# A change to a kernel

A Trainium2 kernel in raw Bass. Each change is traced through the code before it is run; then its result is given, and at the end why.

## The inputs

From the reference program:

~~~python
kernel_name = 'mk_adaln_d1_jaxref_r8_2c10f5'
~~~

The reference program's inputs, by name, type and shape:

~~~text
L0_attn_hidden_states: float32 [16, 256, 128]
L0_attn_Wq: float32 [256, 128]
L0_attn_Wk: float32 [256, 128]
L0_attn_Wv: float32 [128, 128]
L0_attn_Wo: float32 [128, 128]
L0_ffn_Ws: float32 [128, 8]
L0_ffn_bs: float32 [8]
L0_ffn_W1: float32 [8, 128, 512]
L0_ffn_b1: float32 [8, 512]
L0_ffn_W2: float32 [8, 512, 128]
L0_ffn_b2: float32 [8, 128]
L0_c: float32 [16, 128]
L0_wmod: float32 [128, 768]
~~~

## The kernel

This version passes the check below. Parts that the changes do not touch are left out, as marked.

~~~python
import concourse.bass as bass
from concourse import mybir
from contextlib import ExitStack
def adaln_block_kernel(
    nc: bass.Bass,
    x: bass.AP,
    wqk: bass.AP,
    wv: bass.AP,
    wo: bass.AP,
    ws: bass.AP,
    bs: bass.AP,
    w1: bass.AP,
# ... lines 13 to 18 left out
):
    fp32 = mybir.dt.float32
    bf16 = mybir.dt.bfloat16
    i32 = mybir.dt.int32
# ... lines 23 to 26 left out
    P = 128
    NTOK, D = x.shape
    NB = c.shape[0]
    SEQ = NTOK // NB
    NT = NTOK // P
# ... lines 32 to 38 left out
    BK = 64
    NE = ws.shape[1]
    F = w1.shape[2]
    FC = F // P
    CAP = NTOK // NE
    CT = CAP // P
# ... lines 45 to 50 stand in the diff
    COL3, COL0, COL1 = 0, 64, 320
    rows = nc.dram_tensor("token_rows", (NTOK, ROW), fp32).ap()
    modrow = nc.dram_tensor("mod_rows", (3, NB * D), fp32).ap()
    ctx = ExitStack()
    with ctx:
        def sb(name, shape, dt):
            return ctx.enter_context(nc.sbuf_tensor(name, shape, dt))
        def sem(name):
            return ctx.enter_context(nc.semaphore(name))
# ... lines 60 to 67 left out
        ident = sb("ident", [P, P], fp32)
        ones_f = sb("ones_f", [P, P], fp32)
# ... lines 70 to 87 left out
        area_f = area[:, :, :, :].rearrange("p a h t -> p (a h t)").bitcast(fp32)
        HALF = 2 * 16 * UTOK // 2
        wmod_sb = area_f[:, HALF:HALF + 6 * D]
        taken = [HALF + 6 * D]
        def small(n):
            at = taken[0]
            taken[0] += n * D
            v = area_f[0:NB, at:at + n * D]
# ... lines 96 to 106 stand in the diff
        g_sb = area_f[:, at:at + FC * CAP].rearrange("p (k s) -> p k s", k=FC)
        at += FC * CAP
        x_t = [area_f[:, at + n * CAP:at + (n + 1) * CAP] for n in range(2)]
        at += 2 * CAP
        o_b = area_f[:, at:at + CT * D].rearrange("p (j d) -> p j d", j=CT)
# ... lines 112 to 134 left out
        sh = sb("sh", [P, NE, NT], fp32)
        ex = sb("ex", [P, NE, NT], fp32)
        sm = sb("sm", [P, NT], fp32)
# ... lines 138 to 181 stand in the diff
        s_c = sem("cond_loaded")
        s_k0 = sem("consts_zeroed")
        s_const = sem("consts_ready")
# ... lines 185 to 236 left out
        s_cb = sem("routing_consts_ready")
        s_ci = sem("iota_ready")
        s_bias = sem("ffn_biases_loaded")
        s_blk = sem("quadrant_blocks_ready")
        s_r = sem("routing_vector_step")
        s_sh = sem("logits_shifted")
        s_ex = sem("exp_ready")
# ... lines 244 to 265 stand in the diff
        s_xt = sem("x_t_ready")
        s_h1 = sem("hidden_psum")
        s_g = sem("gelu_ready")
        s_op = sem("expert_psum")
# ... lines 270 to 277 stand in the diff
                return
            eng.wait_ge(s, v)
        def units(eng, unit):
            unit(0, 0, True, False)
            with eng.Fori(0, (UNITS - 2) // 2) as it:
# ... lines 283 to 290 left out
        def _(eng):
# ... lines 292 to 302 left out
            eng.dma_start(bs_sb[:, :], bs.unsqueeze(0).broadcast_to([P, NE])).then_inc(s_wa, 16)
# ... lines 304 to 313 left out
            for n, t in enumerate((ga_sb, cb_sb, sb_sb)):
                eng.dma_start(t[:, :, :].rearrange("p b d -> p (b d)"),
                              modrow[n, :].unsqueeze(0).broadcast_to([P, NB * D])).then_inc(s_bc, 16)
# ... lines 317 to 334 left out
            eng.wait_ge(s_cb, 2)
            def unit(u, par, first, last):
                if not first:
                    store_x1(u - 1, 0)
                if not last:
                    stacks(4 * u + 4, 1 - par, 0)
                if not first:
                    store_h2(u - 1, 0)
                    store_x1(u - 1, 1)
                if not last:
                    stacks(4 * u + 5, 1 - par, 1)
                if not first:
                    store_h2(u - 1, 1)
                if not last:
# ... lines 349 to 363 left out
        def _(eng):
            eng.sem_inc(s_x1, 1)
            eng.sem_inc(s_h2c, 1)
            nc.gpsimd.memset(ident[:, :], 0.0).then_inc(s_k0, 1)
            nc.gpsimd.memset(ones_f[:, :], 1.0)
# ... lines 369 to 371 left out
            nc.gpsimd.affine_select(out=ident[:, :], in_=ident[:, :], compare_op=ALU.not_equal, fill=1.0,
                                    base=0, pattern=[[-1, P]], channel_multiplier=1)
            nc.gpsimd.affine_select(out=mask[:, :, :], in_=mask[:, :, :], compare_op=ALU.is_ge, fill=0.0, base=0,
                                    pattern=[[0, 2], [1, BK]], channel_multiplier=-1).then_inc(s_const, 1)
            for p in range(2):
                nc.gpsimd.memset(v_bd[p][:, :, :, :], 0.0)
            nc.gpsimd.memset(csum[:, :], 0.0).then_inc(s_vz, 1)
            eng.dma_start(b1_sb[:, :, :], b1.rearrange("p (e k) -> p e k", e=NE)).then_inc(s_bias, 16)
# ... lines 380 to 406 stand in the diff
                alone(eng)
                nc.gpsimd.tensor_scalar(vare, mom[:, :, 1], EPS_LN, None, ALU.add).then_inc(s_ve, 1)
# ... lines 409 to 415 left out
            def low_part(n, buf):
                eng.wait_ge(s_p2, n + 1)
                nc.gpsimd.tensor_tensor(part[buf][2][:, :], resid[buf][:, :], part[buf][1][:, :], ALU.subtract)\
                    .then_inc(s_p3, 1)
            def residual_add(v, bb):
# ... lines 421 to 423 left out
                nc.gpsimd.tensor_tensor(x1[bb][:, :, :], gated[:, :, :], xall[:, bass.ds(t0, 2), :], ALU.add)\
                    .then_inc(s_x1, 1)
            def modulate2(v, bb):
# ... lines 427 to 430 left out
                nc.gpsimd.tensor_tensor(h2c[:, :, :], xn2[:, :, :],
                                        cb_sb[:, bass.ds(b, 1), :].broadcast_to([P, 2, D]), ALU.mult).then_inc(s_h2c, 1)
                eng.wait_ge(s_h2c, n + 2)
                nc.gpsimd.tensor_tensor(h2[bb][:, :, :], h2c[:, :, :],
                                        sb_sb[:, bass.ds(b, 1), :].broadcast_to([P, 2, D]), ALU.add).then_inc(s_h2, 1)
# ... lines 436 to 440 left out
            eng.dma_start(rows[:, D:2 * D].rearrange("(b n) d -> b n d", b=NB),
                          modout[:, 3, :].unsqueeze(1).broadcast_to([NB, SEQ, D])).then_inc(s_gbrow, 16)
# ... lines 443 to 445 left out
            def unit(u, par, first, last):
                if not first:
# ... lines 448 to 467 left out
            def gather(e):
                eng.wait_ge(s_idx, e + 1)
# ... lines 470 to 475 left out
            def scatter(e):
                eng.wait_ge(s_o, e + 1)
                if e:
                    eng.wait_ge(s_sc, 16 * CT * e)
# ... lines 480 to 495 left out
            eng.wait_ge(s_sc, 16 * CT * NE)
        @block.scalar
        def _(eng):
            eng.wait_ge(s_c, 16)
            nc.scalar.activation(c_exp[:, :], c_sb[:, :], ACT.Exp, scale=-1.0).then_inc(s_mod[0], 1)
            def high_part_of(u, gi):
# ... lines 502 to 504 left out
                nc.scalar.activation(part[gi % 2][0][:, :], ps[:, B_FR, :], ACT.Copy).then_inc(s_p1, 1)
            def middle_part(n, buf):
                eng.wait_ge(s_re, n + 1)
                nc.scalar.activation(part[buf][1][:, :], resid[buf][:, :], ACT.Copy).then_inc(s_p2, 1)
# ... lines 509 to 515 left out
            def v_even(u, par):
                eng.wait_ge(s_vp, u + 1)
                nc.scalar.activation(v_bd[par][0:BK, :, :, 0:HD].rearrange("p j r d -> p (j r) d"),
                                     ps[0:BK, B_FR, :].rearrange("p (a d) -> p a d", d=HD), ACT.Copy).then_inc(s_va, 1)
            def square(Q, sp, half):
                eng.wait_ge(s_scA, 2 * Q + half + 1)
                wait(eng, s_pv, Q - 1)
                nc.scalar.activation(wgt[sp][:, 2 * half:2 * half + 2, :], ps[:, 2 * half:2 * half + 2, :],
                                     ACT.Square, scale=0.25, bias=1.0).then_inc(s_sqA, 1)
            def square2(Q, sp):
                eng.wait_ge(s_scB, Q + 1)
                nc.scalar.activation(wgt2[sp][:, :, :], ps[:, B_S2, :].rearrange("p (c q) -> p c q", c=4),
                                     ACT.Square, scale=0.25, bias=1.0).then_inc(s_sqB, 1)
            def y_copy(v, bb):
                eng.wait_ge(s_ydp, 2 * v + bb + 1)
                nc.scalar.activation(y_d[:, :], ps[:, B_PO, 0:SEQ], ACT.Copy).then_inc(s_yd, 1)
            def h2_copy(v, bb):
                eng.wait_ge(s_h2p, 2 * v + bb + 1)
                nc.scalar.activation(h2_t[:, :], ps[:, B_PO, 0:SEQ], ACT.Copy).then_inc(s_h2t, 1)
# ... lines 535 to 544 left out
            def unit(u, par, first, last):
                for s in range(4):
                    Q = u * 4 + s
                    square(Q, s % 2, 0)
                    if (s == 0 and not first) or (s > 0 and not last):
                        middle_part(4 * u + s + 3, (s + 1) % 2)
                    if s >= 2 and not first:
                        h2_copy(u - 1, s - 2)
                    if s == 2 and not last:
# ... lines 554 to 556 left out
                    if s < 2 and not first:
                        y_copy(u - 1, s)
                    if s == 0 and not last:
                        modulate1(u + 1)
                    if not last:
# ... lines 562 to 566 left out
                h2_copy(UNITS - 1, bb)
            eng.wait_ge(s_cb, 2)
# ... lines 569 to 585 stand in the diff
                    eng.wait_ge(s_h1, FC * e + k + 1)
                    nc.scalar.activation(g_sb[:, k, :], ps[:, k, :], ACT.Gelu_apprx_tanh, bias=b1_sb[:, e, k:k + 1])\
                        .then_inc(s_g, 1)
        @block.vector
        def _(eng):
            eng.sem_inc(s_lg, 1)
            eng.wait_ge(s_mod[0], 1)
            nc.vector.tensor_scalar(c_den[:, :], c_exp[:, :], 1.0, None, ALU.add).then_inc(s_mod[1], 1)
# ... lines 594 to 596 left out
            nc.vector.tensor_tensor(c_silu[:, :], c_sb[:, :], c_sig[:, :], ALU.mult).then_inc(s_mod[3], 1)
# ... lines 598 to 606 left out
            def normalise1(u):
                eng.wait_ge(s_rs1, 1 if isinstance(u, int) and u == 0 else 2)
                wait(eng, s_htp, u)
                for t in range(UT):
                    k = nc.vector.tensor_scalar(xn1[:, t, :],
                                                xall[:, bass.ds(u * UT + t, 1), :].rearrange("p o d -> p (o d)"),
                                                mom1[:, bass.ds(u * UT + t, 1), 0:1].rearrange("p o d -> p (o d)"),
                                                rstd1[:, bass.ds(u * UT + t, 1)], ALU.subtract, ALU.mult)
                k.then_inc(s_xn1, 1)
            def residual(n, buf):
                eng.wait_ge(s_p1, n + 1)
                wait(eng, s_p3, n - 1)
                nc.vector.tensor_tensor(resid[buf][:, :], ps[:, B_FR, :], part[buf][0][:, :], ALU.subtract)\
# ... lines 620 to 624 left out
            def mask_half(Q, sp, half):
                eng.wait_ge(s_sqA, 2 * Q + half + 1)
                w = wgt[sp][:, 2 * half:2 * half + 2, :]
                m2 = mask[:, :, :].rearrange("p a q -> p (a q)").unsqueeze(1).broadcast_to([P, 2, 2 * BK])
# ... lines 629 to 632 left out
                nc.vector.scalar_tensor_tensor(d, d, 1.0, m1, ALU.add, ALU.mult).then_inc(s_mk, 1)
# ... lines 634 to 638 left out
            def y_out(Q, bb, qd):
# ... lines 640 to 642 left out
                nc.vector.tensor_tensor(y_t[:, bb, qd, :].rearrange("p (i q) -> p i q", i=4),
                                        ps[:, B_PV, 0:SEQ].rearrange("p (i q) -> p i q", i=4),
                                        csum[:, :].unsqueeze(2).broadcast_to([P, 4, BK]), ALU.add).then_inc(s_yt, 1)
# ... lines 646 to 683 left out
            def logits(v, bb):
                eng.wait_ge(s_lgp, 2 * v + bb + 1)
                nc.vector.tensor_tensor(lg[:, :, bass.ds(v * UT + 2 * bb, 2)],
                                        ps[:, B_PO, SEQ:SEQ + 2 * NE].rearrange("p (t e) -> p e t", t=2),
                                        bs_sb[:, :].unsqueeze(2).broadcast_to([P, NE, 2]), ALU.add).then_inc(s_lg, 1)
# ... lines 689 to 708 left out
            nc.vector.tensor_scalar(g_sign[:, :, :], g, 0.0, 2.0, ALU.is_ge, ALU.mult)
            nc.vector.scalar_tensor_tensor(g_mag[:, :, :], g, -1.0, g, ALU.mult, ALU.max).then_inc(s_mod[8], 1)
# ... lines 711 to 713 left out
            nc.vector.scalar_tensor_tensor(modout[:, 0:4:3, :], g_sign[:, :, :], 1.0, g_mag[:, :, :],
                                           ALU.subtract, ALU.mult)
            nc.vector.tensor_scalar(modout[:, 1, :], mod_sb[:, 4, :], 1.0, None, ALU.add)
# ... lines 717 to 726 left out
            def unit(u, par, first, last):
                for s in range(4):
                    Q = u * 4 + s
                    if s == 0 and not last:
                        normalise1(u + 1)
                    mask_half(Q, s % 2, 0)
                    if s < 2 and not first:
                        y_norm(u - 1, s)
                    if s in (1, 2) and not first:
                        moments2(u - 1, s - 1)
                    if s == 2 and not last:
# ... lines 738 to 740 left out
                    if s >= 2 and not first:
                        logits(u - 1, s - 2)
                    if s in (1, 2) and not first:
                        normalise2(u - 1, s - 1)
                    if not (first and s == 0):
                        y_out(Q - 1, (s - 1) % 2, ((s - 1) % 4) // 2)
                    if s < 2 and not first:
                        gate(u - 1, s)
# ... lines 749 to 758 stand in the diff
            gate(v, 0)
            y_norm(v, 1)
# ... lines 761 to 768 left out
            def link(ins):
                done[0] += 1
                ins.then_inc(s_r, 1)
                eng.wait_ge(s_r, done[0])
            eng.wait_ge(s_lg, 2 * UNITS + 1)
            link(nc.vector.tensor_reduce(mx[:, :], lg[:, :, :].rearrange("p e t -> p t e"), AX.X, ALU.max))
            nc.vector.tensor_tensor(sh[:, :, :], lg[:, :, :], mx[:, :].unsqueeze(1).broadcast_to([P, NE, NT]),
                                    ALU.subtract).then_inc(s_sh, 1)
            eng.wait_ge(s_ex, 1)
            link(nc.vector.tensor_reduce(sm[:, :], ex[:, :, :].rearrange("p e t -> p t e"), AX.X, ALU.add))
# ... lines 779 to 885 stand in the diff
            eng.wait_ge(s_bias, 32)
            x_copy(0)
            for e in range(NE):
# ... lines 889 to 893 left out
                nc.vector.tensor_tensor(o_b[:, :, :], ps[:, 4 + e % 2, :].rearrange("p (j d) -> p j d", j=CT),
                                        b2_sb[:, e:e + 1, :].broadcast_to([P, CT, D]), ALU.add).then_inc(s_ob, 1)
                eng.wait_ge(s_ob, e + 1)
                if e >= 2:
                    eng.wait_ge(s_sc, 16 * CT * (e - 1))
                g = xg[e % 4]
                for j in range(CT):
                    k = nc.vector.scalar_tensor_tensor(o_sb[e % 2][:, j, :], o_b[:, j, :],
                                                       g[:, j, 2 * D + e:2 * D + e + 1], g[:, j, D:2 * D],
                                                       ALU.mult, ALU.mult)
                k.then_inc(s_o, 1)
        @block.tensor
        def _(eng):
            mm = nc.tensor.matmul
            tr = nc.tensor.transpose
            def to_h_t(u):
                eng.wait_ge(s_xn1, u + 1)
                wait(eng, s_re, 4 * u)
                for t in range(UT):
                    k = tr(ps[:, B_FR, t * P:(t + 1) * P], xn1[:, t, :], ident[:, :])
                k.then_inc(s_htp, 1)
            def project(u, gi):
# ... lines 916 to 920 left out
                mm(ps[:, B_FR, :], wqk_sb[:, gi, :], h_t[:, :], start=True, stop=True).then_inc(s_qkp, 1)
            def project_v(u):
                eng.wait_ge(s_re, 4 * u + 2)
                for j in range(UTOK // BK):
                    for hh in range(2):
                        k = mm(ps[BK * hh:BK * hh + BK, B_FR, j * BK:(j + 1) * BK], h_t[:, j * BK:(j + 1) * BK],
# ... lines 927 to 998 left out
            tr(ps[:, 0, 0:NB], c_silu[:, :], ident[0:NB, 0:NB]).then_inc(s_mod[4], 1)
# ... lines 1000 to 1004 left out
            mm(ps[0:NB, 2, 0:256], c_t[:, :], wmod_sb[:, 512:768], start=True, stop=True).then_inc(s_mod[6], 1)
# ... lines 1006 to 1013 left out
            def unit(u, par, first, last):
                for s in range(4):
# ... lines 1016 to 1024 left out
                    if s < 2 and not first:
                        to_y_token(u - 1, s)
                    if s >= 2 and not first:
                        to_h2_t(u - 1, s - 2, 2 * u)
                    if s == 2 and not last:
# ... lines 1030 to 1032 left out
                    if s == 0 and not first:
                        weighted(Q - 1, 1 - par, 1, 1, 1)
                    if s < 2 and not first:
                        to_y_d(u - 1, s)
                    if s >= 2 and not first:
                        route(u - 1, s - 2)
                    if s == 0 and not last:
                        to_h_t(u + 1)
                    if s > 0 and not last:
# ... lines 1042 to 1044 left out
                    if s < 2 and not first:
                        project_out(u - 1, s)
                    if s == 0 and not last:
# ... lines 1048 to 1055 left out
                to_y_d(v, bb)
                project_out(v, bb)
            for bb in range(2):
# ... lines 1059 to 1094 stand in the diff
                    k = tr(ps[:, 6 + e % 2, j * P:(j + 1) * P], xg[e % 4][:, j, 0:D], ident[:, :])
                k.then_inc(s_xtp, 1)
            to_x_t(0)
            for e in range(NE):
                eng.wait_ge(s_xt, e + 1)
# ... lines 1100 to 1109 stand in the diff
                    for k in range(FC):
                        last = mm(ps[:, 4 + e % 2, j * P:(j + 1) * P], g_sb[:, k, j * P:(j + 1) * P], w2_sb[:, e, k, :],
                                  start=(k == 0), stop=(k == FC - 1))
                last.then_inc(s_op, 1)
# ... lines 1114 to 1142 left out
~~~

## The check

Each version is built for the chip and then run in the instruction-level simulator with its race detector on. The run must end, and the outputs must be finite and agree with the reference within bounds. A version can fail by a data race, a semaphore race, a deadlock, NaN or inf, wrong values, a read of memory that it has not written, or a refusal by the build. The simulator fills memory that was never written with NaN and refuses most reads of bytes that still belong to an earlier tile.

## Change 1, to the kernel above

~~~diff
--- before.py
+++ after.py
@@ -45,6 +45,9 @@
     EPS_LN = 1e-5
     EPS_DEN = 2e-12
     ROW = 2 * D + NE
+    NC = 8
+    NACT = 1024
+    SHIFTS = [27, 24, 21, 18, 15, 12, 9, 6, 3, 0]
     QPART = [0, 0, 0, 1, 1, 2]
     KPART = [0, 1, 2, 0, 1, 0]
     PARTS = [QPART, KPART, QPART, KPART]
@@ -96,11 +99,14 @@
             return v if n == 1 else v.rearrange("b (n d) -> b n d", n=n)
         c_sb, c_exp, c_den, c_sig, c_silu = (small(1) for _ in range(5))
         mod_sb, g_sign, g_mag, modout = small(6), small(2), small(2), small(4)
-        iota_i = area_f[:, taken[0]:taken[0] + 32 * NT].bitcast(i32)
+        iota_i = area_f[:, taken[0]:taken[0] + CT + CAP].bitcast(i32)
+        own2 = area_f[:, taken[0] + CT + CAP:taken[0] + CT + CAP + P].rearrange("p (h e c) -> p h e c", h=2, e=NE)
         area_b = area[:, :, :, :].rearrange("p a h t -> p (a h t)")
-        oh_lo = area_b[:, 0:NE * 32 * NT].rearrange("p (e v t) -> p e v t", e=NE, v=32)
-        at = NE * 32 * NT
-        oh_hi = area_b[:, at:2 * at].rearrange("p (e a v t) -> p e a v t", e=NE, a=2, v=16)
+        p_all = area_f[:, 0:NTOK // 2]
+        p_odd = area_f[:, NTOK // 2:NTOK // 2 + NACT]
+        pr_rep = area_f[:, NTOK:NTOK + NTOK // 2].rearrange("p (t e c) -> p t e c", t=NT, e=NE)
+        hits = area_b[:, 4 * NTOK - NTOK // 2:4 * NTOK]
+        signs = area_b[:, 3 * NTOK:3 * NTOK + NACT]
         xg = [area_f[:, HALF + n * CT * ROW:HALF + (n + 1) * CT * ROW].rearrange("p (j r) -> p j r", j=CT)
               for n in range(4)]
         at = HALF + 4 * CT * ROW
@@ -138,44 +144,39 @@
         rsm = sb("rsm", [P, NT], fp32)
         pr = sb("pr", [P, NE, NT], fp32)
         pr_te = sb("pr_te", [P, NT, NE], fp32)
-        p_t = sb("p_t", [P, 2, P], fp32)
-        hit = sb("hit", [P, 6, P], bf16)
-        cnt = sb("cnt", [P, 6], fp32)
-        blk = sb("blk", [P, P], fp32)
-        cand = sb("cand", [P, 2], fp32)
-        cand_low = sb("cand_low", [P, 2], fp32)
-        cand3 = sb("cand3", [P, 2, 3], fp32)
-        next3 = sb("next3", [P, 2, 3], fp32)
-        steps = sb("steps", [P, 2, 4], fp32)
-        next_steps = sb("next_steps", [P, 2, 4], fp32)
-        reached = sb("reached", [P, 2, 3], fp32)
-        steps_up = sb("steps_up", [P, 2], fp32)
-        upd = sb("upd", [P, 2], fp32)
-        thr_d = sb("thr_d", [P, 2, 4], fp32)
-        thr = sb("thr", [P, NE], fp32)
-        upper = sb("upper", [P, P], bf16)
-        ones_b = sb("ones_b", [P, P], bf16)
-        not_first = sb("not_first", [P, 2 * NE, NT], bf16)
-        iota_v = sb("iota_v", [P, 32, NT], bf16)
-        iota_t = sb("iota_t", [P, 16, NT], bf16)
-        iota_p = sb("iota_p", [P, 1], fp32)
-        pick = sb("pick", [P, 2, NE, NT], bf16)
-        seen = sb("seen", [P, 2, NE, NT], bf16)
-        seen_x = sb("seen_x", [P, 2, NE, NT], bf16)
-        cgt = sb("cgt", [P, NE], fp32)
-        pos = sb("pos", [P, 2, NE, NT], fp32)
-        pos_m = sb("pos_m", [P, NE, NT], fp32)
-        pos_i = sb("pos_i", [P, NE, NT], i32)
-        lo_i = sb("lo_i", [P, NE, NT], i32)
-        hi_i = sb("hi_i", [P, NE, NT], i32)
-        lo_b = sb("lo_b", [P, NE, NT], bf16)
-        hi_b = sb("hi_b", [P, NE, NT], bf16)
-        idx_p = sb("idx_p", [P, NE, 16], fp32)
-        idx_s = sb("idx_s", [P, NE, 16], i32)
+        cnt = sb("cnt", [P, 1], fp32)
+        cnt_s = sb("cnt_s", [P, 1], fp32)
+        reached = sb("reached", [P, NE * NC], fp32)
+        steps_up = sb("steps_up", [P, 1], fp32)
+        delta = sb("delta", [P, 1], i32)
+        next_base = sb("next_base", [P, 2], i32)
+        base = sb("base", [P, 2], i32)
+        digits = sb("digits", [P, len(SHIFTS)], i32)
+        part_i = sb("part_i", [P, 1], i32)
+        fold = sb("fold", [P, NE * NC], fp32)
+        fold_s = sb("fold_s", [P, NE * NC], fp32)
+        own = sb("own", [P, NE * NC], fp32)
+        sel = sb("sel", [P, NE], fp32)
+        thr_sel = sb("thr_sel", [P, NE], fp32)
+        blk32 = sb("blk32", [P, P], bf16)
+        before32 = sb("before32", [P, P], bf16)
+        upto = sb("upto", [P, P], bf16)
+        after = sb("after", [P, P], bf16)
+        slot = sb("slot", [P, CT], fp32)
+        slot_i = sb("slot_i", [P, CAP], mybir.dt.int16)
+        pick = sb("pick", [P, 2, 4, 2 * NT + 1], bf16)
+        pick_t = sb("pick_t", [P, 4, P], bf16)
+        n_tile = sb("n_tile", [P, 4], bf16)
+        first = sb("first", [P, 4], fp32)
+        begun = sb("begun", [P, 4, CAP], bf16)
+        low = sb("low", [P, P], bf16)
+        inside = sb("inside", [P, NE, CT], fp32)
+        tok_i = sb("tok_i", [P, NE, CT], i32)
         idx = sb("idx", [P, NE, CT], i32)
         o_sb = [sb(f"o_sb{n}", [P, CT, D], fp32) for n in range(2)]
         ps = ctx.enter_context(nc.psum_tensor("ps", [P, 8, 512], fp32))
         B_S2, B_PV, B_FR, B_PO = 4, 5, 6, 7
+        SLOT_BANK = [6, 0, 1, 2, 3, 7, 4, 5]
         s_x = sem("x_loaded")
         s_wa = sem("attention_weights_loaded")
         s_wf = sem("ffn_weights_loaded")
@@ -244,22 +245,29 @@
         s_pr = sem("probs_ready")
         s_pte = sem("probs_by_token")
         s_pro = sem("probs_stored")
-        s_ptp = sem("probs_t_psum")
-        s_cmp = sem("compared")
+        s_ptp = sem("probs_by_candidate_psum")
+        s_rep = [sem(f"probs_repeated_{n}") for n in ("first", "second")]
+        s_podd = sem("probs_odd_ready")
+        s_pall = sem("probs_second_half_ready")
+        s_pex = sem("probs_first_half_ready")
         s_cnt = sem("counted")
-        s_nxt = sem("next_candidates_ready")
-        s_low = sem("cand_low_ready")
-        s_upd = sem("update_ready")
-        s_cand = sem("cand_ready")
-        s_td = sem("threshold_spread")
+        s_cns = sem("signs_summed")
+        s_tot = sem("totals_psum")
+        s_rch = sem("reached_counted")
+        s_dl = sem("delta_ready")
+        s_bs = sem("base_ready")
+        s_ts = sem("threshold_selected")
         s_thp = sem("threshold_psum")
-        s_seen = sem("seen_ready")
-        s_posp = sem("positions_psum")
-        s_ohh = sem("high_one_hot_ready")
-        s_ohp = sem("high_one_hot_times_partition")
-        s_oh = sem("one_hots_ready")
-        s_ixp = sem("index_psum")
-        s_ixc = sem("index_copied")
+        s_pick = sem("picked")
+        s_ptk = sem("pick_t_psum")
+        s_nt = sem("tile_counts_ready")
+        s_pkt = sem("pick_t_ready")
+        s_fp = sem("first_psum")
+        s_first = sem("first_ready")
+        s_beg = sem("begun_ready")
+        s_sl = sem("slots_psum")
+        s_in = sem("inside_ready")
+        s_tok = sem("token_ready")
         s_idx = sem("index_ready")
         s_xg = [sem(f"gathered{n}") for n in range(4)]
         s_xtp = sem("x_t_psum")
@@ -270,8 +278,6 @@
         s_ob = sem("expert_biased")
         s_o = sem("expert_ready")
         s_sc = sem("scattered")
-        EXP_STEPS = [32, 16, 8, 4, 2, 1]
-        QUARTERINGS = 12
         NX = 4
         def wait(eng, s, v):
             if isinstance(v, int) and v <= 0:
@@ -380,27 +386,42 @@
             eng.dma_start(b2_sb[:, :, :].rearrange("p e d -> p (e d)"),
                           b2.rearrange("e d -> (e d)").unsqueeze(0).broadcast_to([P, NE * D])).then_inc(s_bias, 16)
             def routing_constants():
-                nc.gpsimd.memset(blk[:, :], 0.0)
-                nc.gpsimd.memset(upper[:, :], 1.0)
-                nc.gpsimd.memset(ones_b[:, :], 1.0)
-                nc.gpsimd.memset(not_first[:, :, :], 1.0).then_inc(s_cb, 1)
+                nc.gpsimd.memset(own2[:, :, :, :], 1.0)
+                nc.gpsimd.memset(blk32[:, :], 1.0)
+                nc.gpsimd.memset(upto[:, :], 1.0)
+                nc.gpsimd.memset(after[:, :], 1.0)
+                nc.gpsimd.memset(sel[:, :], 0.0)
+                nc.gpsimd.memset(pick[:, :, :, 0:1], 0.0)
+                nc.gpsimd.memset(pick_t[:, :, P - 1:P], 1.0).then_inc(s_cb, 1)
                 eng.wait_ge(s_cb, 1)
-                nc.gpsimd.memset(not_first[:, :, 0:1], 0.0)
-                nc.gpsimd.affine_select(out=upper[:, :], in_=upper[:, :], compare_op=ALU.is_gt, fill=0.0, base=0,
+                nc.gpsimd.affine_select(out=own2[:, :, :, :], in_=own2[:, :, :, :], compare_op=ALU.is_ge, fill=0.0,
+                                        base=0, pattern=[[-NE * NC, 2], [-NC, NE], [0, NC]], channel_multiplier=1)
+                nc.gpsimd.affine_select(out=blk32[:, :], in_=blk32[:, :], compare_op=ALU.is_ge, fill=0.0, base=0,
+                                        pattern=[[-32, 4], [0, 32]], channel_multiplier=1)
+                nc.gpsimd.affine_select(out=upto[:, :], in_=upto[:, :], compare_op=ALU.is_ge, fill=0.0, base=0,
                                         pattern=[[1, P]], channel_multiplier=-1)
-                nc.gpsimd.iota(iota_i[:, 0:1], pattern=[[0, 1]], base=0, channel_multiplier=1).then_inc(s_ci, 1)
+                nc.gpsimd.affine_select(out=after[:, :], in_=after[:, :], compare_op=ALU.is_gt, fill=0.0, base=0,
+                                        pattern=[[-1, P]], channel_multiplier=1)
+                nc.gpsimd.affine_select(out=sel[:, :], in_=sel[:, :], compare_op=ALU.not_equal, fill=1.0, base=0,
+                                        pattern=[[-NC, NE]], channel_multiplier=1)
+                nc.gpsimd.iota(part_i[:, :], pattern=[[0, 1]], base=0, channel_multiplier=1)
+                nc.gpsimd.iota(iota_i[:, 0:CT], pattern=[[P, CT]], base=0, channel_multiplier=1)
+                nc.gpsimd.iota(iota_i[:, CT:CT + CAP], pattern=[[1, CAP]], base=0, channel_multiplier=0).then_inc(s_ci, 1)
                 eng.wait_ge(s_ci, 1)
-                nc.gpsimd.tensor_copy(iota_p[:, :], iota_i[:, 0:1]).then_inc(s_ci, 1)
+                nc.gpsimd.affine_select(out=own2[:, :, :, :], in_=own2[:, :, :, :], compare_op=ALU.is_ge, fill=0.0,
+                                        base=NC - 1, pattern=[[NE * NC, 2], [NC, NE], [0, NC]], channel_multiplier=-1)
+                nc.gpsimd.affine_select(out=blk32[:, :], in_=blk32[:, :], compare_op=ALU.is_ge, fill=0.0, base=31,
+                                        pattern=[[32, 4], [0, 32]], channel_multiplier=-1)
+                nc.gpsimd.tensor_copy(slot[:, :], iota_i[:, 0:CT])
+                nc.gpsimd.tensor_copy(slot_i[:, :], iota_i[:, CT:CT + CAP]).then_inc(s_ci, 1)
                 eng.wait_ge(s_ci, 2)
-                nc.gpsimd.iota(iota_i, pattern=[[1, 32], [0, NT]], base=0, channel_multiplier=0).then_inc(s_ci, 1)
+                nc.gpsimd.tensor_tensor(own[:, :].rearrange("p (e c) -> p e c", e=NE), own2[:, 0, :, :], own2[:, 1, :, :],
+                                        ALU.add)
+                nc.gpsimd.tensor_tensor(fold[:, :], ident[:, 0:P // 2], ident[:, P // 2:P], ALU.add).then_inc(s_ci, 1)
                 eng.wait_ge(s_ci, 3)
-                nc.gpsimd.tensor_copy(iota_v[:, :, :].rearrange("p v t -> p (v t)"), iota_i).then_inc(s_ci, 1)
-                eng.wait_ge(s_ci, 4)
-                nc.gpsimd.iota(iota_i[:, 0:16 * NT], pattern=[[0, 16], [1, NT]], base=0, channel_multiplier=0)\
-                    .then_inc(s_ci, 1)
-                eng.wait_ge(s_ci, 5)
-                nc.gpsimd.tensor_copy(iota_t[:, :, :].rearrange("p v t -> p (v t)"), iota_i[:, 0:16 * NT])\
-                    .then_inc(s_cb, 1)
+                nc.gpsimd.tensor_scalar(fold_s[:, :], fold[:, :], -0.5, None, ALU.mult)
+                nc.gpsimd.affine_select(out=before32[:, :], in_=blk32[:, :], compare_op=ALU.is_gt, fill=0.0, base=0,
+                                        pattern=[[1, P]], channel_multiplier=-1).then_inc(s_cb, 1)
             def rstd(n, s_mo, s_ve, s_rs, mom, vare, rs):
                 cols = vare.shape[1]
                 eng.wait_ge(s_mo, n + 1)
@@ -569,17 +590,23 @@
             eng.wait_ge(s_sh, 1)
             nc.scalar.activation(ex[:, :, :], sh[:, :, :], ACT.Exp).then_inc(s_ex, 1)
             eng.wait_ge(s_pr, 1)
+            nc.scalar.activation(pr_rep[:, NT // 2:NT, :, :],
+                                 pr[:, :, NT // 2:NT].rearrange("p e t -> p t e").unsqueeze(3)
+                                 .broadcast_to([P, NT // 2, NE, NC]), ACT.Copy).then_inc(s_rep[1], 1)
             nc.scalar.activation(pr_te[:, :, :].rearrange("p t e -> p e t"), pr[:, :, :], ACT.Copy).then_inc(s_pte, 1)
-            for e in range(NE):
-                eng.wait_ge(s_ohh, e + 1)
-                nc.scalar.activation(oh_hi[:, e, 0, :, :].rearrange("p v t -> p (v t)"),
-                                     oh_hi[:, e, 1, :, :].rearrange("p v t -> p (v t)"), ACT.Copy,
-                                     scale=iota_p[:, 0:1]).then_inc(s_ohp, 1)
-            for g in range(2):
-                eng.wait_ge(s_ixp, g + 1)
-                nc.scalar.activation(idx_p[:, 4 * g:4 * g + 4, :],
-                                     ps[:, 4 + g, 0:P].rearrange("p (e a v) -> p e a v", e=4, a=2)[:, :, 0, :],
-                                     ACT.Copy).then_inc(s_ixc, 1)
+            for n in range(2, 4):
+                eng.wait_ge(s_ptp, n + 1)
+                nc.scalar.activation(p_all[:, 512 * n:512 * n + 512], ps[:, n, :], ACT.Copy).then_inc(s_pall, 1)
+            for n in range(len(SHIFTS) - 1):
+                eng.wait_ge(s_podd, 2)
+                eng.wait_ge(s_bs, n + 2)
+                nc.scalar.activation(signs, p_odd, ACT.Sign, scale=-1.0, bias=base[:, 1:2].bitcast(fp32),
+                                     accum_out=cnt_s[:, :]).then_inc(s_cns, 1)
+                if n < 2:
+                    nc.scalar.activation(p_all[:, 512 * n:512 * n + 512], ps[:, n, :], ACT.Copy).then_inc(s_pex, 1)
+            eng.wait_ge(s_nt, 1)
+            nc.scalar.activation(pick_t[:, :, 0:P - 1], ps[:, 2, :].rearrange("p (g q) -> p g q", g=4)[:, :, 0:P - 1],
+                                 ACT.Copy).then_inc(s_pkt, 1)
             eng.wait_ge(s_bias, 32)
             for e in range(NE):
                 for k in range(FC):
@@ -749,10 +776,11 @@
                     if not last:
                         residual(4 * u + 4 + s, s % 2)
             units(eng, unit)
-            eng.wait_ge(s_cb, 1)
-            for q in range(4):
-                k = nc.vector.memset(blk[32 * q:32 * q + 32, 32 * q:32 * q + 32], 1.0)
-            k.then_inc(s_blk, 1)
+            eng.wait_ge(s_cb, 2)
+            for n, shift in enumerate(SHIFTS):
+                k = nc.vector.tensor_scalar(digits[:, n:n + 1], part_i[:, :], NC - 1, shift, ALU.bitwise_and,
+                                        ALU.logical_shift_left)
+            k.then_inc(s_bs, 1)
             v = UNITS - 1
             y_norm(v, 0)
             y_out(4 * UNITS - 1, 1, 1)
@@ -779,107 +807,70 @@
             link(nc.vector.reciprocal(rsm[:, :], sm[:, :]))
             nc.vector.tensor_tensor(pr[:, :, :], ex[:, :, :], rsm[:, :].unsqueeze(1).broadcast_to([P, NE, NT]),
                                     ALU.mult).then_inc(s_pr, 1)
-            nc.vector.memset(cand[:, :], 2.0 ** -63)
-            eng.wait_ge(s_ptp, 1)
-            link(nc.vector.tensor_copy(p_t[:, :, :], ps[:, 0, 0:2 * P].rearrange("p (h q) -> p h q", h=2)))
-            def compare():
-                for h in range(2):
-                    k = nc.vector.tensor_scalar(hit[:, h, :], p_t[:, h, :], cand[:, h:h + 1], 0.0, ALU.is_ge, ALU.add,
-                                                accum_out=cnt[:, h:h + 1])
-                k.then_inc(s_cmp, 1)
-            total = ps[:, 1, 0:2]
-            for n, s in enumerate(EXP_STEPS):
-                up, down = 2.0 ** s, 2.0 ** -s
-                compare()
-                eng.wait_ge(s_cnt, n + 1)
-                link(nc.vector.tensor_scalar(upd[:, :], total, float(CAP), up - down, ALU.is_ge, ALU.mult))
-                link(nc.vector.scalar_tensor_tensor(cand[:, :], upd[:, :], down, cand[:, :], ALU.add, ALU.mult))
-            NEXP = len(EXP_STEPS) + 1
-            compare()
-            eng.wait_ge(s_cnt, NEXP)
-            link(nc.vector.tensor_scalar(upd[:, :], total, float(CAP), 0.5, ALU.is_ge, ALU.mult))
-            link(nc.vector.scalar_tensor_tensor(cand_low[:, :], upd[:, :], 0.5, cand[:, :], ALU.add, ALU.mult))
-            for k in range(3):
-                nc.vector.tensor_scalar(steps[:, :, k], cand_low[:, :], ((k + 1) / 4 - 1) / 2, None, ALU.mult)
-                nc.vector.tensor_scalar(cand3[:, :, k], cand_low[:, :], 1 + (k + 1) / 2, None, ALU.mult)
-            link(nc.vector.tensor_scalar(steps[:, :, 3], cand_low[:, :], 0.5, None, ALU.mult))
-            def compare3():
-                for h in range(2):
-                    for c in range(3):
-                        k = nc.vector.tensor_scalar(hit[:, 3 * h + c, :], p_t[:, h, :], cand3[:, h, c:c + 1], 0.0,
-                                                    ALU.is_ge, ALU.add, accum_out=cnt[:, 3 * h + c:3 * h + c + 1])
-                k.then_inc(s_cmp, 1)
-            def count_reached():
-                for h in range(2):
-                    k = nc.vector.tensor_scalar(reached[:, h, :], ps[:, 1, 3 * h:3 * h + 3], float(CAP), 0.0,
-                                                ALU.is_ge, ALU.add, accum_out=steps_up[:, h:h + 1])
-                return k
-            with eng.Fori(0, QUARTERINGS - 1) as i:
-                compare3()
-                nc.vector.tensor_tensor(next3[:, :, :], cand3[:, :, 0:1].broadcast_to([P, 2, 3]), steps[:, :, 0:3],
-                                        ALU.add)
-                nc.vector.tensor_scalar(next_steps[:, :, :], steps[:, :, :], 0.25, None, ALU.mult).then_inc(s_nxt, 1)
-                eng.wait_ge(s_cnt, NEXP + 1 + i)
-                count_reached().then_inc(s_upd, 1)
-                eng.wait_ge(s_nxt, i + 1)
-                eng.wait_ge(s_upd, i + 1)
-                for h in range(2):
-                    k = nc.vector.scalar_tensor_tensor(cand3[:, h, :], steps[:, h, 3:4].broadcast_to([P, 3]),
-                                                       steps_up[:, h:h + 1], next3[:, h, :], ALU.mult, ALU.add)
-                k.then_inc(s_cand, 1)
-                eng.wait_ge(s_cand, 2 * i + 1)
-                nc.vector.tensor_copy(steps[:, :, :], next_steps[:, :, :]).then_inc(s_cand, 1)
-                eng.wait_ge(s_cand, 2 * i + 2)
-            compare3()
-            link(nc.vector.tensor_tensor(cand_low[:, :], cand3[:, :, 0], steps[:, :, 3], ALU.subtract))
-            eng.wait_ge(s_cnt, NEXP + QUARTERINGS)
-            link(count_reached())
-            link(nc.vector.tensor_tensor(upd[:, :], steps_up[:, :], steps[:, :, 3], ALU.mult))
-            link(nc.vector.tensor_tensor(cand[:, :], cand_low[:, :], upd[:, :], ALU.add))
-            sel = ident[:, 0:P:32]
-            nc.vector.tensor_tensor(thr_d[:, :, :], sel.unsqueeze(1).broadcast_to([P, 2, 4]),
-                                    cand[:, :].unsqueeze(2).broadcast_to([P, 2, 4]), ALU.mult).then_inc(s_td, 1)
+            eng.wait_ge(s_bs, 1)
+            nc.vector.memset(base[:, 0:1], 0)
+            nc.vector.tensor_copy(base[:, 1:2], digits[:, 0:1]).then_inc(s_bs, 1)
+            nc.vector.tensor_copy(pr_rep[:, 0:NT // 2, :, :],
+                                  pr[:, :, 0:NT // 2].rearrange("p e t -> p t e").unsqueeze(3)
+                                  .broadcast_to([P, NT // 2, NE, NC])).then_inc(s_rep[0], 1)
+            for n in range(2):
+                eng.wait_ge(s_ptp, n + 1)
+                nc.vector.tensor_scalar(p_odd[:, 512 * n:512 * n + 512].bitcast(i32), ps[:, n, :].bitcast(i32), 1, None,
+                                        ALU.bitwise_or).then_inc(s_podd, 1)
+            eng.wait_ge(s_pall, 2)
+            for n, shift in enumerate(SHIFTS):
+                last = n == len(SHIFTS) - 1
+                if last:
+                    eng.wait_ge(s_pex, 2)
+                eng.wait_ge(s_bs, n + 2)
+                c0 = 0 if last else NACT
+                nc.vector.tensor_scalar(hits[:, c0:], p_all[:, c0:], base[:, 1:2].bitcast(fp32), 0.0, ALU.is_ge, ALU.add,
+                                        accum_out=cnt[:, :]).then_inc(s_cnt, 1)
+                if not last:
+                    nc.vector.tensor_copy(next_base[:, 0:1], base[:, 0:1])
+                    nc.vector.tensor_tensor(next_base[:, 1:2], base[:, 0:1], digits[:, n + 1:n + 2], ALU.bitwise_or)
+                eng.wait_ge(s_tot, n + 1)
+                nc.vector.scalar_tensor_tensor(reached[:, :], ps[:, 4, 0:NE * NC], float(CAP if last else CAP - NACT),
+                                               own[:, :], ALU.is_ge, ALU.mult, accum_out=steps_up[:, :])                    .then_inc(s_rch, 1)
+                eng.wait_ge(s_rch, n + 1)
+                nc.vector.tensor_scalar(delta[:, :], steps_up[:, :], -1.0, 2.0 ** shift, ALU.add, ALU.mult)                    .then_inc(s_dl, 1)
+                eng.wait_ge(s_dl, n + 1)
+                if last:
+                    nc.vector.tensor_tensor(base[:, 0:1], base[:, 0:1], delta[:, :], ALU.bitwise_or).then_inc(s_bs, 1)
+                else:
+                    nc.vector.tensor_tensor(base[:, :], next_base[:, :], delta[:, :].broadcast_to([P, 2]),
+                                            ALU.bitwise_or).then_inc(s_bs, 1)
+            eng.wait_ge(s_bs, len(SHIFTS) + 2)
+            nc.vector.tensor_scalar(thr_sel[:, :], sel[:, :], base[:, 0:1].bitcast(fp32), None, ALU.mult)\
+                .then_inc(s_ts, 1)
             eng.wait_ge(s_thp, 1)
-            link(nc.vector.tensor_copy(thr[:, :], ps[:, 1, 8:8 + NE]))
-            thr_b = thr[:, :].unsqueeze(2).broadcast_to([P, NE, NT])
-            nc.vector.tensor_tensor(pick[:, 0, :, :], pr[:, :, :], thr_b, ALU.is_gt)
-            link(nc.vector.tensor_tensor(pick[:, 1, :, :], pr[:, :, :], thr_b, ALU.is_equal))
-            eng.wait_ge(s_cb, 2)
-            flat = lambda a: a[:, :, :, :].rearrange("p a e t -> p (a e t)")
-            link(nc.vector.tensor_tensor_scan(flat(seen), not_first[:, :, :].rearrange("p g t -> p (g t)"), flat(pick),
-                                              0.0, ALU.mult, ALU.add))
-            nc.vector.tensor_tensor(flat(seen_x), flat(seen), flat(pick), ALU.subtract).then_inc(s_seen, 1)
-            eng.wait_ge(s_posp, 1)
-            nc.vector.tensor_copy(cgt[:, :], ps[:, 3, 0:NE])
-            link(nc.vector.scalar_tensor_tensor(flat(pos), flat(pick), -float(NTOK), ps[:, 2, :], ALU.mult, ALU.add))
-            link(nc.vector.tensor_tensor(pos[:, 1, :, :], pos[:, 1, :, :],
-                                         cgt[:, :].unsqueeze(2).broadcast_to([P, NE, NT]), ALU.add))
-            link(nc.vector.tensor_tensor(pos_m[:, :, :], pos[:, 0, :, :], pos[:, 1, :, :], ALU.min))
-            link(nc.vector.tensor_scalar(pos_i[:, :, :], pos_m[:, :, :], float(NTOK), None, ALU.add))
-            nc.vector.tensor_scalar(lo_i[:, :, :], pos_i[:, :, :], 31, None, ALU.bitwise_and)
-            link(nc.vector.tensor_scalar(hi_i[:, :, :], pos_i[:, :, :], 5, None, ALU.logical_shift_right))
-            nc.vector.tensor_copy(lo_b[:, :, :], lo_i[:, :, :])
-            link(nc.vector.tensor_copy(hi_b[:, :, :], hi_i[:, :, :]))
+            for h in range(2):
+                thr_b = ps[:, 4, 64 + 4 * h:68 + 4 * h].unsqueeze(2).broadcast_to([P, 4, NT])
+                nc.vector.tensor_tensor(pick[:, h, :, 1:NT + 1], pr[:, 4 * h:4 * h + 4, :], thr_b, ALU.is_gt)
+                k = nc.vector.tensor_tensor(pick[:, h, :, NT + 1:2 * NT + 1], pr[:, 4 * h:4 * h + 4, :], thr_b, ALU.is_equal)
+            k.then_inc(s_pick, 1)
+            eng.wait_ge(s_ptk, 1)
+            nc.vector.tensor_copy(n_tile[:, :], ps[:, 2, P - 1:512:P]).then_inc(s_nt, 1)
+            eng.wait_ge(s_fp, 1)
+            nc.vector.tensor_copy(first[:, :], ps[:, 3, 0:4]).then_inc(s_first, 1)
+            eng.wait_ge(s_first, 1)
+            for h in range(2):
+                for a in range(2):
+                    g = 2 * a + h
+                    k = nc.vector.tensor_scalar(begun[:, g, :], slot_i[:, :], first[:, g:g + 1], None, ALU.is_ge)
+                k.then_inc(s_beg, 1)
             for e in range(NE):
-                nc.vector.tensor_tensor(oh_hi[:, e, 1, :, :], hi_b[:, e, :].unsqueeze(1).broadcast_to([P, 16, NT]),
-                                        iota_v[:, 0:16, :], ALU.is_equal).then_inc(s_ohh, 1)
-                nc.vector.tensor_tensor(oh_lo[:, e, :, :], lo_b[:, e, :].unsqueeze(1).broadcast_to([P, 32, NT]),
-                                        iota_v[:, :, :], ALU.is_equal)
-                eng.wait_ge(s_ohp, e + 1)
-                nc.vector.tensor_tensor(oh_hi[:, e, 1, :, :], oh_hi[:, e, 1, :, :], iota_t[:, :, :], ALU.mult)\
-                    .then_inc(s_oh, 1)
-            for g in range(2):
-                eng.wait_ge(s_ixc, g + 1)
-                link(nc.vector.scalar_tensor_tensor(
-                    idx_s[:, 4 * g:4 * g + 4, :],
-                    ps[:, 4 + g, 0:P].rearrange("p (e a v) -> p e a v", e=4, a=2)[:, :, 1, :], float(P),
-                    idx_p[:, 4 * g:4 * g + 4, :], ALU.mult, ALU.add))
-                for e in range(4 * g, 4 * g + 4):
-                    for cc in range(4):
-                        q = 32 * (e % 4)
-                        k = nc.vector.tensor_copy(idx[32 * cc:32 * cc + 32, e, :],
-                                                  idx_s[q:q + 32, e, CT * cc:CT * cc + CT])
-                    k.then_inc(s_idx, 1)
+                eng.wait_ge(s_sl, e // 4 + 1)
+                bank = SLOT_BANK[e]
+                for j in range(CT):
+                    k = nc.vector.tensor_scalar(low[:, 0:P - 1], ps[:, bank, j * P:(j + 1) * P - 1], slot[:, j:j + 1],
+                                                -float(P), ALU.is_le, ALU.add, accum_out=inside[:, e, j:j + 1])
+                k.then_inc(s_in, 1)
+                eng.wait_ge(s_in, e + 1)
+                nc.vector.scalar_tensor_tensor(tok_i[:, e, :], ps[:, bank, P - 1:512:P], float(P), inside[:, e, :],
+                                               ALU.mult, ALU.add).then_inc(s_tok, 1)
+                eng.wait_ge(s_tok, e + 1)
+                nc.vector.tensor_scalar(idx[:, e, :], tok_i[:, e, :], NTOK - 1, None, ALU.bitwise_and).then_inc(s_idx, 1)
             def x_copy(e):
                 eng.wait_ge(s_xtp, e + 1)
                 nc.vector.tensor_copy(x_t[e % 2], ps[:, 6 + e % 2, :]).then_inc(s_xt, 1)
@@ -1059,36 +1050,50 @@
                 to_h2_t(v, bb, 2 * v + 2)
                 route(v, bb)
             eng.wait_ge(s_pr, 1)
-            prf = pr[:, :, :].rearrange("p e t -> p (e t)")
+            for i in range(NT // 2):
+                if i % 8 == 0:
+                    eng.wait_ge(s_rep[i // 8], 1)
+                k = tr(ps[:, i // 4, i % 4 * P:(i % 4 + 1) * P],
+                       pr_rep[:, 2 * i:2 * i + 2, :, :].rearrange("p t e c -> p (t e c)"), ident[:, :])
+                if i % 4 == 3:
+                    k.then_inc(s_ptp, 1)
+            eng.wait_ge(s_cb, 2)
+            for n in range(len(SHIFTS)):
+                last = n == len(SHIFTS) - 1
+                if not last:
+                    eng.wait_ge(s_cns, n + 1)
+                    mm(ps[:, 4, 0:NE * NC], cnt_s[:, 0:1].broadcast_to([P, P]), fold_s[:, :], start=True, stop=False)
+                eng.wait_ge(s_cnt, n + 1)
+                mm(ps[:, 4, 0:NE * NC], cnt[:, 0:1].broadcast_to([P, P]), fold[:, :], start=last, stop=True)                    .then_inc(s_tot, 1)
+            eng.wait_ge(s_ts, 1)
+            mm(ps[:, 4, 64:64 + NE], ones_f[:, :], thr_sel[:, :], start=True, stop=True).then_inc(s_thp, 1)
+            eng.wait_ge(s_pick, 1)
             for h in range(2):
-                k = tr(ps[:, 0, h * P:(h + 1) * P], prf[:, h * P:(h + 1) * P], ident[:, :])
-            k.then_inc(s_ptp, 1)
-            eng.wait_ge(s_cb, 2)
-            eng.wait_ge(s_blk, 1)
-            with eng.Fori(0, len(EXP_STEPS) + 1) as i:
-                eng.wait_ge(s_cmp, i + 1)
-                mm(ps[:, 1, 0:2], blk[:, :], cnt[:, 0:2], start=True, stop=True).then_inc(s_cnt, 1)
-            with eng.Fori(0, QUARTERINGS) as i:
-                eng.wait_ge(s_cmp, i + len(EXP_STEPS) + 2)
-                mm(ps[:, 1, 0:6], blk[:, :], cnt[:, :], start=True, stop=True).then_inc(s_cnt, 1)
-            eng.wait_ge(s_td, 1)
-            mm(ps[:, 1, 8:8 + NE], ones_f[:, :], thr_d[:, :, :].rearrange("p h q -> p (h q)"), start=True, stop=True)\
-                .then_inc(s_thp, 1)
-            eng.wait_ge(s_seen, 1)
-            flat = lambda a: a[:, :, :, :].rearrange("p a e t -> p (a e t)")
-            mm(ps[:, 2, :], upper[:, :], flat(pick), start=True, stop=False)
-            mm(ps[:, 2, :], ones_b[:, :], flat(seen_x), start=False, stop=True)
-            mm(ps[:, 3, 0:NE], ones_b[:, :], seen[:, 0, :, NT - 1], start=True, stop=True).then_inc(s_posp, 1)
-            for g in range(2):
-                eng.wait_ge(s_oh, 4 * g + 4)
-                for t in range(NT):
-                    k = mm(ps[:, 4 + g, 0:P], oh_lo[:, 4 * g:4 * g + 4, :, t].rearrange("p e v -> p (e v)"),
-                           oh_hi[:, 4 * g:4 * g + 4, :, :, t].rearrange("p e a v -> p (e a v)"),
-                           start=(t == 0), stop=(t == NT - 1))
-                k.then_inc(s_ixp, 1)
+                for a in range(2):
+                    for q in range(4):
+                        at = ps[32 * q:32 * q + 32, 2, (2 * a + h) * P:(2 * a + h + 1) * P]
+                        mm(at, pick[:, h, q, 1 + 32 * a:33 + 32 * a], upto[:, :], start=True, stop=False)
+                        k = mm(at, pick[:, h, q, 32 * a:32 + 32 * a], after[:, :], start=False, stop=True)
+            k.then_inc(s_ptk, 1)
+            eng.wait_ge(s_nt, 1)
+            mm(ps[:, 3, 0:4], before32[:, :], n_tile[:, :], start=True, stop=False, skip_group_check=True)
+            mm(ps[:, 3, 2:4], blk32[:, :], n_tile[:, 0:2], start=False, stop=True, skip_group_check=True).then_inc(s_fp, 1)
+            eng.wait_ge(s_pkt, 1)
+            for h in range(2):
+                eng.wait_ge(s_beg, h + 1)
+                for j in range(CT):
+                    for a in range(2):
+                        for q in range(4):
+                            g = 2 * a + h
+                            k = mm(ps[:, SLOT_BANK[4 * h + q], j * P:(j + 1) * P],
+                                   begun[32 * q:32 * q + 32, g, j * P:(j + 1) * P],
+                                   pick_t[32 * q:32 * q + 32, g, :], start=(a == 0), stop=(a == 1))
+                k.then_inc(s_sl, 1)
             eng.wait_ge(s_wf, 16 * (1 + NE))
             def to_x_t(e):
                 eng.wait_ge(s_xg[e % 4], 16 * CT * (e // 4 + 1))
+                if e == 1:
+                    eng.wait_ge(s_idx, 6)
                 if e >= 2:
                     eng.wait_ge(s_xt, e - 1)
                 for j in range(CT):
@@ -1100,10 +1105,14 @@
                 for k in range(FC):
                     if e:
                         eng.wait_ge(s_g, FC * (e - 1) + k + 1)
+                    else:
+                        eng.wait_ge(s_idx, k + 2)
                     mm(ps[:, k, :], w1_sb[:, e, k * P:(k + 1) * P], x_t[e % 2], start=True, stop=True).then_inc(s_h1, 1)
                 if e + 1 < NE:
                     to_x_t(e + 1)
                 eng.wait_ge(s_g, FC * e + FC)
+                if e < 2:
+                    eng.wait_ge(s_idx, 7 + e)
                 if e >= 2:
                     eng.wait_ge(s_ob, e - 1)
                 for j in range(CT):
~~~

### Trace

1. The diff, in order.
- Constants: `NC = 8`, `NACT = 1024`, ten `SHIFTS`.
- Aliases of `area`: `iota_i`, `own2`, `p_all`, `p_odd`, `pr_rep`, `hits`, `signs`.
- SBUF tensors: the old search and one-hot buffers go; `digits`, `base`, `fold`, `own`, `pick`, `pick_t`, `begun`, `low` and others come.
- Semaphores: `s_rep`, `s_podd`, `s_pall`, `s_pex`, `s_cns`, `s_tot`, `s_rch`, `s_dl`, `s_bs`, and those of the index stage.
- GpSimd: new constants, `s_ci` to 3, `s_cb` to 2.
- ScalarE: replicated probabilities, PSUM copies, Sign counts, `pick_t`.
- VectorE: digits, a radix search, picks, `begun`, indices.
- TensorE: 16 transposes, count matmuls, prefix matmuls, slot matmuls, new waits before FFN banks are reused.

2. Sizes. The PSUM slices give CT=4, CAP=512, NE=8, so NTOK=4096 and NT=32; D=128, FC=4 and ROW=264. With UTOK=512, HALF is 8192 fp32. In fp32 columns: `p_all` 0..2048, `p_odd` 2048..3072, `pr_rep` 4096..6144, `signs` 6144..6656, `hits` 7168..8192. All are disjoint and below HALF. `iota_i` is at 11392..11908 and `own2` at 11908..12036, past the `small` buffers and shorter than the old 1024 columns. They overlap `xg[3]`, but their last GpSimd reads finish before `wait_ge(s_ci, 3)`. The removed tensors outweigh the added ones, so space shrinks.

3. Is any constant read early? The memsets end in `s_cb` 1, the first selects and iotas in `s_ci` 1, the second selects and copies in `s_ci` 2, and `own` and `fold` in 3. Only then do `fold_s` and `before32` start, and `s_cb` reaches 2. Each read follows a wait on a later increment of the producing queue, and every op reads partitions its own Q7 core wrote. Sync waits `s_cb` 2 before its unit work, so VectorE's stronger `wait_ge(s_cb, 2)` after the units adds no cycle. The removed `s_blk` wait goes together with its increment. The 4x32 pattern on the flat `blk32` covers 128 elements; whether the builder wants matching ranks is not printed.

4. Constant values. `own[p, 8e+c]` is 1 when p mod 64 lies in 8e..8e+7. `fold[p, j]` is 1 for j = p mod 64. `sel[8e, e]` is 1. `blk32` is block diagonal and `before32` strictly earlier in the block. `upto[p, r]` is r≥p and `after[p, r]` is p>r.

5. Transposes. i=0..7 need tiles 0..15, written by VectorE under `s_rep[0]`; i=8..15 need ScalarE's under `s_rep[1]`. `s_ptp` rises after i=3, 7, 11, 15. VectorE reads banks 0 and 1 at 1 and 2; ScalarE reads 2 and 3 at 3 and 4. ScalarE's later reads of banks 0 and 1 follow `wait_ge(s_podd, 2)`. No bank has two engines at once.

6. Search, n=0. `s_bs` is 1 from digits and 2 from base. ScalarE sums sign(base−p_odd) over 1024 columns; count is 512−S/2 per parity, two parities give the missing 1024, hence `CAP - NACT`. Can equality upset it? `p_odd` has bit 0 set, and candidates through shift 3 have it clear, so none are equal and the ordering is kept. TensorE adds `fold_s` (start) and `fold` (stop) into bank 4. `steps_up` counts reached candidates; c=0 always reaches, so delta is (k−1)·2^shift, at most 7·2^27, exact in fp32 and inside int32. Column 0 becomes base|delta and column 1 base|digit|delta, with disjoint bits.

7. Middle n=4: the wait is `s_bs` 6, fed by 2+4 increments. `base` is overwritten only after `s_tot` 5, which TensorE raises after `s_cns` 5 and `s_cnt` 5, so ScalarE's bias read has finished. `cnt` and `cnt_s` are rewritten only after `s_tot`. Bank 4 is rewritten only after the next counts, behind the read of `reached`. Last n=9: `s_pex` 2 makes all 2048 columns valid, `start=last` is True, and the comparison is with CAP. `s_bs` ends at 12, equal to `len(SHIFTS) + 2`. `next_base` has no increment of its own, but the later `s_rch` increment on the same queue is waited before its read. The Trainium skill's VectorE page warns that a same-engine read after write needs a semaphore; `s_rch` and `s_dl` supply it.

8. Picks. `thr_b` is one PSUM input beside SBUF `pr`, which is legal. Element 0 of `pick` is zero, 1..32 greater, 33..64 equal. For tile t, the two matmuls give the inclusive count in t up to r plus the previous tile's count after r, at most 128 and exact in bf16. Column 127 gives the tile count. For a=1, t=0 the previous column is element 32, the last greater tile, as needed. Each output is in a quadrant of bank 2 and groups are sequential, so a clear loses no open sum.

9. `first`: `before32` writes columns 0..3 with start; `blk32` adds greater-totals to 2..3, whose bits are set. Bank 2 is read by VectorE, then by ScalarE after `s_nt`; TensorE is meanwhile in bank 3. ScalarE fills columns 0..126 of `pick_t`; GpSimd wrote 127.

10. Slot matmuls. Do different row tiles share a bank? q picks the row tile and `SLOT_BANK[4*h+q]` gives 6,0,1,2 for h=0 and 3,7,4,5 for h=1. Each row tile has its own bank, satisfying the PSUM page's rule on row tiles. For one j, a=0 starts and a=1 adds, with no other start in that bank between. Bank 2 waits on `s_pkt`; bank 3 waits on `s_beg`, after `s_first`. VectorE reads h=0 banks while TensorE fills h=1's.

11. Values. The sum telescopes to first[T]+upto(r); counting those ≤ slot gives the position, and column 127 gives T+1. The token is 128(T+1)+count−128, masked by 4095 so equal tiles fold back. This needs `-float(P)` added once. If it were added per element, 127·(−128) is +128 mod 4096 and every index would be off by two tiles. The earlier uses all pass 0.0, so they do not separate the readings; the Trainium skill does not say. The choice of one −P matches a seeded reduction.

12. `low` is rewritten four times per expert without a wait. Nobody reads it, and the VectorE queue is strict FIFO with the pipe flushed between ops; only its accumulators matter, and they have separate columns. `s_in` and `s_tok` guard the reads.

13. FFN reuse. `to_x_t(0)` in bank 6 follows gather 0, after `s_idx` 1. Bank 7 held expert 5: wait 6. Banks 0..3 held experts 1..4: waits k+2 = 2..5. Bank 4 held expert 6: wait 7. Bank 5 held 7: wait 8. All match. Nothing VectorE needs for `s_idx` depends on those matmuls, so no cycle. Slots now run p+128j, and gather and scatter share `idx`; their bodies are left out.

14. Weighing: no race, cycle or unwritten read was found. The riskiest new accesses are the PSUM bank reuses, closed by `eng.wait_ge(s_idx, k + 2)` and its companions. The remaining doubt is the once-only seed of `accum_out` in step 11, then builder acceptance of the select pattern. The forecast is a pass.

Verdict before the run: it passes the check (chance of passing: 82 in 100).

### Result

The version failed with a data race.

~~~text
RaceCondition: Single-core race (core 0)
READ(pr) without proper synchronization with prior op WRITE(pr) which is DVE instruction #570, but this READ is only synchronized with DVE instructions through #569.
Prior Instruction I-2285 : DVE TensorTensor wait:S[routing_vector_step]>=3 out=[dt.float32@pr_set:[[256, 128], [1, 256]]] in=[dt.float32@ex_set:[[256, 128], [1, 256]], dt.float32@rsm_set:[[32, 128], [0, 8], [1, 32]]] op=AluOpType.mult  update:S[probs_ready]++1
Current Instruction I-2289 : DVE TensorCopy out=[dt.float32@area_set+4096:[[16384, 128], [1, 1024]]] in=[dt.float32@pr_set:[[256, 128], [1, 16], [32, 8], [0, 8]]]  update:S[probs_repeated_first]++1
~~~

## Trying a fix

The message names a same-engine read after write. The prior instruction, I-2285, is VectorE's multiply of `ex` by `rsm` into `pr`, DVE number 570, which raises `probs_ready`. The current one, I-2289, copies tiles 0 to 15 of `pr` into `pr_rep` and is synchronised only through 569. Between them VectorE waits for `s_bs` at 1, which the digits raised much earlier, then runs a memset and a small copy. Neither orders the multiply's completion. The removed code read `pr` on VectorE only after waits on TensorE's results; the added `tensor_copy(pr_rep[:, 0:NT // 2, :, :]` set the fault off. The repair must make VectorE wait for `s_pr` at 1. ScalarE and TensorE already wait for it, and the later picks on VectorE are then covered too.

~~~diff
--- before.py
+++ after.py
@@ -811,4 +811,5 @@
             nc.vector.memset(base[:, 0:1], 0)
             nc.vector.tensor_copy(base[:, 1:2], digits[:, 0:1]).then_inc(s_bs, 1)
+            eng.wait_ge(s_pr, 1)
             nc.vector.tensor_copy(pr_rep[:, 0:NT // 2, :, :],
                                   pr[:, :, 0:NT // 2].rearrange("p e t -> p t e").unsqueeze(3)
~~~

The multiply into `pr` raises `s_pr` on completion, so the new wait puts the copy after instruction 570. That increment precedes the wait in the same queue and needs nothing behind it, so no cycle arises, and no count or space changes. A later fault may have been hidden: the repeated unsynchronised writes of `low`, the once-only seed of `accum_out`, or the indices' values. These weigh less than the clear match with the message. Chance of passing: 82 in 100.

The patched version failed with a data race.

~~~text
RaceCondition: Single-core race (core 0)
WRITE(low) without proper synchronization with prior op WRITE(low) which is DVE instruction #645, but this WRITE is only synchronized with DVE instructions through #642.
Prior Instruction I-2412 : DVE TensorScalarPtr wait:S[slots_psum]>=1 out=[dt.bfloat16@low_set:[[128, 128], [1, 127]], dt.float32@inside_set:[[32, 128], [1, 1]]] in=[dt.float32@ps_set+3072:[[4096, 128], [1, 127]], dt.float32@slot_set:[[4, 128], [1, 1]], -128] op0=AluOpType.is_le reverse0=False op1=AluOpType.add reverse1=False apply_transpose=False is_tensor_scalar_addr=False is_scalar_tensor_tensor=False is_tensor_tensor_scan=False negate_second_output=False 
[cut]
~~~

### A second try, on top of the first

The first fault is gone: the `pr` copy is no longer reported, and a fault it hid now shows. The message, cut at its end, names a write of `low` that follows another write of `low`, DVE instruction 645, while VectorE is synchronised only through 642. The prior one, I-2412, waited for `slots_psum` at 1 and reads `ps` at 3072, which is bank 6, the bank of expert 0, with j=0. The loop `for j in range(CT)` gives all four instructions the same `low[:, 0:P - 1]` as output, with no wait between them. Step 12 took queue order as enough. A repair must give each j its own columns; the next expert's reuse already follows `eng.wait_ge(s_in, e + 1)`. Waits inside the loop would serialise counts that are independent. `hits` and `signs` are rewritten only behind waits.

~~~diff
--- before.py
+++ after.py
@@ -170,5 +170,5 @@
         first = sb("first", [P, 4], fp32)
         begun = sb("begun", [P, 4, CAP], bf16)
-        low = sb("low", [P, P], bf16)
+        low = sb("low", [P, CT, P], bf16)
         inside = sb("inside", [P, NE, CT], fp32)
         tok_i = sb("tok_i", [P, NE, CT], i32)
@@ -865,5 +865,5 @@
                 bank = SLOT_BANK[e]
                 for j in range(CT):
-                    k = nc.vector.tensor_scalar(low[:, 0:P - 1], ps[:, bank, j * P:(j + 1) * P - 1], slot[:, j:j + 1],
+                    k = nc.vector.tensor_scalar(low[:, j, 0:P - 1], ps[:, bank, j * P:(j + 1) * P - 1], slot[:, j:j + 1],
                                                 -float(P), ALU.is_le, ALU.add, accum_out=inside[:, e, j:j + 1])
                 k.then_inc(s_in, 1)
~~~

With one row of `low` per j, the four writes of an expert touch disjoint bytes, and the wait on `s_in` covers the four before the next expert starts. `low` grows by 768 bytes per partition, less than the removed buffers freed. No semaphore count changes. The search and picks have already run without a report. What remains is the seed of `accum_out`, which only the final values test, and the bank reuse in the expert stage. Chance of passing: 85 in 100.

The patched version passed the check.

The run confirms both repairs together; the first wait had already moved the run on to `low`. The patched version, not run on a chip, cures both reported races. One row of `low` per `j` costs 768 bytes per partition and keeps the four counts free of waits between them. The second try's "must give each j its own columns" is too strong: a wait between each two of the writes would also have ordered them, and the VectorE queue takes the four counts in order in any case. Nobody reads `low`, so that patch changes no result. The pass also bears out the `-float(P)` seed being added once. No other printed place needs mending.

## Why change 1 failed

The rule that decides the first fault is that, off TensorE, a same-engine read needs a wait whose count covers the write, or an explicit drain after the write. The Trainium skill's VectorE page agrees that the DRAIN makes no same-engine read after write safe. Before the change, VectorE's later reads of `pr` stood behind `eng.wait_ge(s_ptp, 1)`, which TensorE raised only after its own wait on `s_pr`.

The second fault has a like rule: off TensorE, two writes of the same bytes by one engine need a wait or an explicit drain between them, or separate bytes. The old `compare3` kept to it, with a separate column of `hit` for each of its six ops.

Chip harm is unclear for `pr`. The page measured stale reads between consecutive ops and says that one intervening DVE op removes them. Here two stand between, but each is one element wide per partition; this case was not run on a chip. For `low` no result could be harmed, since only the separate `inside` columns are read.

The trace in hindsight. Step 5 is where the first fault was passed over. It says that `i=0..7` need tiles "written by VectorE under `s_rep[0]`" and checks TensorE's side, not what orders VectorE's own read of `pr`. Step 7 stated the needed rule for `s_rch` and `s_dl` but did not carry it back to the copy. Step 6 took `s_bs` 1 "from digits" without noting that this increment is older than `pr`. The printed lines suffice for the find.

Step 12 is where the second was passed over. It saw the four unwaited rewrites of `low[:, 0:P - 1]` and excused them by FIFO order and the pipe flush. It was right that nobody reads `low`, but the check also asks for order between two writes, as the second message shows. Step 14's "no race" is false on both counts. Its remaining doubt, the once-only seed of step 11, turned out well: the patched version gives the right values.

To carry over. When, off TensorE, a change adds a read or a rewrite of a tensor on the engine that wrote it, find after the write an explicit drain of that engine, or the wait whose count includes that write's increment or that of a later compute instruction of the same engine, directly or through another engine that waited for it; a wait on a semaphore raised by earlier work does not count, even if consumers on other engines wait correctly. There, a rewrite of a scratch output that nobody reads needs the same wait or drain, or bytes of its own.
